# Edge-attribute prefetch in the message-sum phase: semaphore handshake between the sync queue and the tensor engine

A Trainium2 kernel in raw Bass, reviewed for correctness before it was run.

## The reference

~~~python
import numpy as np
import jax
import jax.numpy as jnp
def _softmax(x, axis=-1):
    return jax.nn.softmax(x, axis=axis)
def _gelu(x):
    return jax.nn.gelu(x, approximate=True)
def _silu(x):
    return jax.nn.silu(x)
def _sigmoid(x):
    return jax.nn.sigmoid(x)
def _layernorm(x, axis=-1, eps=1e-05):
    m = jnp.mean(x, axis=axis, keepdims=True)
    v = jnp.var(x, axis=axis, keepdims=True)
    return (x - m) / jnp.sqrt(v + eps)
def _scatter_add(tgt, idx, src, axis=0):
    return tgt.at[idx].add(src)
def _segment_sum(src, seg, n):
    return jax.ops.segment_sum(src, seg, n)
kernel_name = 'mk_gnn_preln_d4_gnn_r8_098d6d'
def setup_inputs(seed: int=0):
    np.random.seed(seed)
    _w = jnp.asarray
    def _rec_inputs():
        import jax
        import jax.numpy as jnp
        _gk = jax.random.key(seed)
        x = -0.000202 + 1 * jax.random.normal(jax.random.fold_in(_gk, 1), (6250, 64), jnp.float32)
        src = jax.random.randint(jax.random.fold_in(_gk, 2), (200000,), 0, 6250, jnp.int32)
        dst = jnp.minimum((6250 * jax.random.uniform(jax.random.fold_in(_gk, 3), (200000,)) ** 2.0).astype(jnp.int32), 49999)
        _o = jnp.argsort(dst, stable=True)
        src = src[_o]
        dst = dst[_o]
        edge_attr_32 = -5.16925e-05 + 1.00005 * jax.random.normal(jax.random.fold_in(_gk, 13), (200000, 32), jnp.float32)
        edge_attr_64 = -9.77346e-05 + 0.999888 * jax.random.normal(jax.random.fold_in(_gk, 14), (200000, 64), jnp.float32)
        edge_weight = jax.random.uniform(jax.random.fold_in(_gk, 16), (200000,), jnp.float32, 0.0, 0.999998)
        return (x, src, dst, edge_attr_32, edge_attr_64, edge_weight)
    x, src, dst, edge_attr_32, edge_attr_64, edge_weight = _rec_inputs()
    def _L0_gnn_setup():
        import jax, jax.numpy as jnp
        import numpy as np
        N_NODES = 12500
        N_EDGES = 400000
        EDGE_OUT = 32
        HID = 128
        NODE_OUT = 64
        N_GRAPHS = 16
        key = jax.random.key(seed)
        ks = jax.random.split(key, 9)
        x = jax.random.normal(ks[0], (N_NODES, 64), dtype=jnp.float32)
        edge_index = jax.random.randint(ks[1], (2, N_EDGES), 0, N_NODES, dtype=jnp.int64)
        edge_attr = jax.random.normal(ks[2], (N_EDGES, EDGE_OUT), dtype=jnp.float32)
        u = jax.random.normal(ks[3], (N_GRAPHS, 1), dtype=jnp.float32)
        batch = jnp.sort(jax.random.randint(ks[4], (N_NODES,), 0, N_GRAPHS, dtype=jnp.int64))
        d_in = 3 * EDGE_OUT + 1
        W1 = jax.random.normal(ks[5], (d_in, HID), dtype=jnp.float32) / np.sqrt(d_in)
        b1 = jnp.zeros((HID,), dtype=jnp.float32)
        W2 = jax.random.normal(ks[6], (HID, NODE_OUT), dtype=jnp.float32) / np.sqrt(HID)
        b2 = jnp.zeros((NODE_OUT,), dtype=jnp.float32)
        return {'x': x, 'edge_index': edge_index, 'edge_attr': edge_attr, 'u': u, 'batch': batch, 'W1': W1, 'b1': b1, 'W2': W2, 'b2': b2}
    _L0_gnn_all = _L0_gnn_setup()
    _L0_gnn_in = {k: v for k, v in _L0_gnn_all.items() if k in ('u', 'W1', 'b1', 'W2', 'b2')}
    del _L0_gnn_all
    def _L1_gnn_setup():
        import jax, jax.numpy as jnp
        import numpy as np
        N_NODES = 12500
        N_EDGES = 200000
        D_FEAT = 64
        EMB_DIM = 64
        def _norm_by_degree(x, degree):
            return x * jax.lax.rsqrt(jnp.maximum(degree.astype(x.dtype), 1.0))[:, None]
        key = jax.random.key(seed)
        k1, k2, k3, k4 = jax.random.split(key, 4)
        x = jax.random.normal(k1, (N_NODES, D_FEAT), dtype=jnp.float32)
        senders = jax.random.randint(k2, (N_EDGES,), 0, N_NODES, dtype=jnp.int32)
        receivers = jax.random.randint(k3, (N_EDGES,), 0, N_NODES, dtype=jnp.int32)
        W = jax.random.normal(k4, (2 * D_FEAT, EMB_DIM), dtype=jnp.float32) * (1.0 / np.sqrt(2 * D_FEAT))
        b = jnp.zeros((EMB_DIM,), dtype=jnp.float32)
        return {'x': x, 'senders': senders, 'receivers': receivers, 'W': W, 'b': b}
    _L1_gnn_all = _L1_gnn_setup()
    _L1_gnn_in = {k: v for k, v in _L1_gnn_all.items() if k in ('W', 'b')}
    del _L1_gnn_all
    def _L2_gnn_setup():
        import jax, jax.numpy as jnp
        import numpy as np
        N_NODES = 6250
        N_EDGES = 100000
        D_FEAT = 64
        key = jax.random.key(seed)
        k1, k2, k3 = jax.random.split(key, 3)
        x = jax.random.normal(k1, (N_NODES, D_FEAT), dtype=jnp.float32)
        edge_index = jax.random.randint(k2, (2, N_EDGES), 0, N_NODES, dtype=jnp.int64)
        edge_weight = jax.random.uniform(k3, (N_EDGES,), dtype=jnp.float32)
        eps = jnp.zeros((1,), dtype=jnp.float32)
        return {'x': x, 'edge_index': edge_index, 'edge_weight': edge_weight, 'eps': eps}
    _L2_gnn_all = _L2_gnn_setup()
    _L2_gnn_in = {k: v for k, v in _L2_gnn_all.items() if k in ('eps',)}
    del _L2_gnn_all
    def _L3_gnn_setup():
        import jax, jax.numpy as jnp
        import numpy as np
        N = 6250
        E = 100000
        H = 64
        R = 2
        def _gru_cell(x, h, w_ih, b_ih, w_hh, b_hh):
            gi = x @ w_ih.T + b_ih
            gh = h @ w_hh.T + b_hh
            i_r, i_z, i_n = jnp.split(gi, 3, axis=1)
            h_r, h_z, h_n = jnp.split(gh, 3, axis=1)
            r = jax.nn.sigmoid(i_r + h_r)
            z = jax.nn.sigmoid(i_z + h_z)
            n = jnp.tanh(i_n + r * h_n)
            return (1.0 - z) * n + z * h
        key = jax.random.key(seed)
        ks = jax.random.split(key, 10)
        s = 1.0 / np.sqrt(H)
        return {'hv': jax.random.normal(ks[0], (N, H), jnp.float32), 'he': jax.random.normal(ks[1], (E, H), jnp.float32), 'src': jax.random.randint(ks[2], (E,), 0, N, jnp.int32), 'dst': jax.random.randint(ks[3], (E,), 0, N, jnp.int32), 'w_msg': jax.random.uniform(ks[4], (R, 2 * H, 3 * H), jnp.float32, -s, s), 'b_msg': jax.random.uniform(ks[5], (R, 2 * H), jnp.float32, -s, s), 'w_ih': jax.random.uniform(ks[6], (R, 3 * H, 2 * H), jnp.float32, -s, s), 'w_hh': jax.random.uniform(ks[7], (R, 3 * H, H), jnp.float32, -s, s), 'b_ih': jax.random.uniform(ks[8], (R, 3 * H), jnp.float32, -s, s), 'b_hh': jax.random.uniform(ks[9], (R, 3 * H), jnp.float32, -s, s)}
    _L3_gnn_all = _L3_gnn_setup()
    _L3_gnn_in = {k: v for k, v in _L3_gnn_all.items() if k in ('w_msg', 'b_msg', 'w_ih', 'w_hh', 'b_ih', 'b_hh')}
    del _L3_gnn_all
    return {'x': x, 'src': src, 'dst': dst, 'edge_attr_32': edge_attr_32, 'edge_attr_64': edge_attr_64, 'edge_weight': edge_weight, 'L0_gnn_u': _L0_gnn_in['u'], 'L0_gnn_W1': _L0_gnn_in['W1'], 'L0_gnn_b1': _L0_gnn_in['b1'], 'L0_gnn_W2': _L0_gnn_in['W2'], 'L0_gnn_b2': _L0_gnn_in['b2'], 'L1_gnn_W': _L1_gnn_in['W'], 'L1_gnn_b': _L1_gnn_in['b'], 'L2_gnn_eps': _L2_gnn_in['eps'], 'L3_gnn_w_msg': _L3_gnn_in['w_msg'], 'L3_gnn_b_msg': _L3_gnn_in['b_msg'], 'L3_gnn_w_ih': _L3_gnn_in['w_ih'], 'L3_gnn_w_hh': _L3_gnn_in['w_hh'], 'L3_gnn_b_ih': _L3_gnn_in['b_ih'], 'L3_gnn_b_hh': _L3_gnn_in['b_hh']}
def reference(x, src, dst, edge_attr_32, edge_attr_64, edge_weight, L0_gnn_u, L0_gnn_W1, L0_gnn_b1, L0_gnn_W2, L0_gnn_b2, L1_gnn_W, L1_gnn_b, L2_gnn_eps, L3_gnn_w_msg, L3_gnn_b_msg, L3_gnn_w_ih, L3_gnn_w_hh, L3_gnn_b_ih, L3_gnn_b_hh):
    import jax
    import jax.numpy as jnp
    def _L0_gnn_ref(x, edge_index, edge_attr, u, batch, W1, b1, W2, b2):
        import jax, jax.numpy as jnp
        import numpy as np
        N_NODES = 12500
        N_EDGES = 400000
        EDGE_OUT = 32
        HID = 128
        NODE_OUT = 64
        N_GRAPHS = 16
        N = x.shape[0]
        row = edge_index[0]
        seg_sum = jax.ops.segment_sum(edge_attr, row, num_segments=N)
        seg_max = jax.ops.segment_max(edge_attr, row, num_segments=N)
        cnt = jax.ops.segment_sum(jnp.ones((edge_attr.shape[0], 1), edge_attr.dtype), row, num_segments=N)
        seg_mean = seg_sum / jnp.maximum(cnt, 1.0)
        seg_max = jnp.where(cnt > 0, seg_max, 0.0)
        h = jnp.concatenate([seg_sum, seg_max, seg_mean, u[batch]], axis=1)
        h = jax.nn.relu(h @ W1 + b1)
        return h @ W2 + b2
    def _L1_gnn_ref(x, senders, receivers, W, b):
        import jax, jax.numpy as jnp
        import numpy as np
        N_NODES = 12500
        N_EDGES = 200000
        D_FEAT = 64
        EMB_DIM = 64
        def _norm_by_degree(x, degree):
            return x * jax.lax.rsqrt(jnp.maximum(degree.astype(x.dtype), 1.0))[:, None]
        n = x.shape[0]
        all_nodes = jnp.arange(n, dtype=senders.dtype)
        s = jnp.concatenate([senders, all_nodes])
        r = jnp.concatenate([receivers, all_nodes])
        ones = jnp.ones_like(s)
        deg_s = jax.ops.segment_sum(ones, s, num_segments=n)
        deg_r = jax.ops.segment_sum(ones, r, num_segments=n)
        xn = _norm_by_degree(x, deg_s)
        summed = jax.ops.segment_sum(xn[s], r, num_segments=n)
        mean = summed / jnp.maximum(deg_r.astype(x.dtype), 1.0)[:, None]
        x_updated = _norm_by_degree(mean, deg_r)
        combined = jnp.concatenate([x, x_updated], axis=-1)
        return combined @ W + b
    def _L2_gnn_ref(x, edge_index, edge_weight, eps):
        import jax, jax.numpy as jnp
        import numpy as np
        N_NODES = 6250
        N_EDGES = 100000
        D_FEAT = 64
        row, col = (edge_index[0], edge_index[1])
        w = jnp.where(row != col, edge_weight, jnp.zeros_like(edge_weight))
        msgs = w[:, None] * x[col]
        agg = jax.ops.segment_sum(msgs, row, num_segments=x.shape[0])
        return (1.0 + eps[0]) * x + agg
    def _L3_gnn_ref(hv, he, src, dst, w_msg, b_msg, w_ih, w_hh, b_ih, b_hh):
        import jax, jax.numpy as jnp
        import numpy as np
        N = 6250
        E = 100000
        H = 64
        R = 2
        def _gru_cell(x, h, w_ih, b_ih, w_hh, b_hh):
            gi = x @ w_ih.T + b_ih
            gh = h @ w_hh.T + b_hh
            i_r, i_z, i_n = jnp.split(gi, 3, axis=1)
            h_r, h_z, h_n = jnp.split(gh, 3, axis=1)
            r = jax.nn.sigmoid(i_r + h_r)
            z = jax.nn.sigmoid(i_z + h_z)
            n = jnp.tanh(i_n + r * h_n)
            return (1.0 - z) * n + z * h
        n_nodes = hv.shape[0]
        for t in range(R):
            msg_in = jnp.concatenate([hv[dst], hv[src], he], axis=1)
            e_act = msg_in @ w_msg[t].T + b_msg[t]
            a = jax.ops.segment_sum(e_act, dst, num_segments=n_nodes)
            hv = _gru_cell(a, hv, w_ih[t], b_ih[t], w_hh[t], b_hh[t])
        return hv
    edge_index = jnp.stack([src, dst])
    batch0 = jnp.zeros((6250,), jnp.int32)
    h = jnp.maximum(_layernorm(x, axis=-1), 0.0)
    x = x + _L0_gnn_ref(h, edge_index, edge_attr_32, L0_gnn_u, batch0, L0_gnn_W1, L0_gnn_b1, L0_gnn_W2, L0_gnn_b2)
    h = jnp.maximum(_layernorm(x, axis=-1), 0.0)
    x = x + _L1_gnn_ref(h, src, dst, L1_gnn_W, L1_gnn_b)
    h = jnp.maximum(_layernorm(x, axis=-1), 0.0)
    x = x + _L2_gnn_ref(h, edge_index, edge_weight, L2_gnn_eps)
    h = jnp.maximum(_layernorm(x, axis=-1), 0.0)
    x = x + _L3_gnn_ref(h, edge_attr_64, src, dst, L3_gnn_w_msg, L3_gnn_b_msg, L3_gnn_w_ih, L3_gnn_w_hh, L3_gnn_b_ih, L3_gnn_b_hh)
    return x
_drawn_inputs = setup_inputs
def setup_inputs(seed=0):
    import zlib
    import numpy as np
    out = dict(_drawn_inputs(seed))
    spreads = {'L0_gnn_b1': (0.0, 0.1), 'L0_gnn_b2': (0.0, 0.1), 'L1_gnn_b': (0.0, 0.1)}
    factors = {'L3_gnn_w_hh': 3.446, 'L3_gnn_b_ih': 23.776, 'L3_gnn_b_hh': 26.227}
    for name, (base, spread) in spreads.items():
        noise = np.random.default_rng([zlib.crc32(name.encode()), seed]).standard_normal(out[name].shape)
        drawn = base * np.exp(spread * noise) if base else spread * noise
        out[name] = jnp.asarray(drawn.astype(out[name].dtype))
    for name, factor in factors.items():
        out[name] = (out[name] * factor).astype(out[name].dtype)
    return out
~~~

## The kernel before

This version failed with a semaphore race:

~~~text
SemaphoreRace: PE (I-12506) waits for semaphore $120 attr_in0_112 >= 16, which can be met by SP (I-12756) (incremented it to 16) and also by SP (I-12756) (incremented it to 32): on hardware the wait may pass after either.
~~~

Parts that the change does not touch are left out, as marked.

~~~python
from contextlib import ExitStack
import concourse.bass as bass
from concourse import mybir
from concourse.alu_op_type import AluOpType as ALU
F32 = mybir.dt.float32
BF16 = mybir.dt.bfloat16
FP16 = mybir.dt.float16
I32 = mybir.dt.int32
ACT = mybir.ActivationFunctionType
AX_X = mybir.AxisListType.X
PE, DVE, ACTE = mybir.EngineType.PE, mybir.EngineType.DVE, mybir.EngineType.Activation
SPE = mybir.EngineType.SP
P = 128
N = 6250
E = 200000
EP = 125
NT = E // EP
D = 64
DA = 32
HID = 128
HI = -(-N // P)
W = 8
KEYW = HI * W
NWIN = 800
WGRP = 4
SLAB_W = 40
NSLAB = NWIN // SLAB_W
SLAB = SLAB_W * W
SPAN = 2 * SLAB
NPAD = NWIN * W
NB = NPAD // P
HGRP = 16
TPAD = NT + WGRP
RU = 16
RG = RU // 2
WT = NWIN * RU // NT
QUAD = 4
NG = NT // RG
ROW = DA + 3
TB = -(-NT // P)
TLAST = NT - (TB - 1) * P
KB = -(-NWIN // P)
GT = 16
SG = 2 * HI
ST = SG * GT
SBLK = -(-ST // P)
STAIL = ST - (SBLK - 1) * P
DUMMY = HI * P - 1
RING = 8
VT = 4
SW = 64
WB = P // SW
SHIFT = SW.bit_length() - 1
HUGE = 3.0e38
KEY_SCALE = 1.0 / 8
RANGES = "the ranges are worked out within the tiles"
class Scope(ExitStack):
# ... lines 58 to 62 left out
    def sb(self, name, shape, dt):
        return self.enter_context(self.nc.sbuf_tensor(name + self.turn, shape, dt))
    def ps(self, name, shape, dt=F32):
        return self.enter_context(self.nc.psum_tensor(name + self.turn, shape, dt))
    def sem(self, name):
        Scope.made += 1
        handle = self.nc.alloc_semaphore(f"{name}_{Scope.made}")
# ... lines 70 to 191 left out
def count_sources(nc, g):
    with Scope(nc) as s:
# ... lines 194 to 222 left out
        def _(pe):
            pe.sem_inc(oh_used, 2)
            nc.tensor.matmul(hist[:, :], g["zerob"][:, 0:P], g["zerob"][:, 0:HI], start=True, stop=True)
            with pe.Fori(0, NG // 2) as i:
# ... lines 227 to 236 left out
def rank_and_build(nc, g, edge_attr_32, sorted_rows, slabs):
    with Scope(nc) as s:
# ... lines 239 to 285 left out
        MOST = NWIN * NT
        RING = 2 * SLAB_W // WT
        attr_in, scattered = (attr0, attr1), (scattered0, scattered1)
        attrs = edge_attr_32.rearrange("(p j) c -> p (j c)", p=EP)
        ALL = 16 * RG
        @block.sync
        def _(sp):
            sp.sem_inc(slab_free, RING)
            with sp.Fori(0, NG // 2 // RING) as r:
                for k in range(2):
                    with sp.Fori(0, RING // 2) as m:
                        i = r * RING + k * (RING // 2) + m
                        for h in range(2):
                            sp.wait_ge(rows_ready, 2 * i + h + 1)
                            sp.dma_start(attr[:, h].rearrange("p j c -> p (j c)"),
                                         attrs[:, bass.ds((2 * i + h) * RG * DA, RG * DA)]).then_inc(attr_in[h], 16)
                    n = r * 2 + k
                    sp.wait_ge(copied, n * SLAB_W + SLAB_W + 2)
# ... lines 304 to 306 left out
                    sp.wait_ge(stored[k], r * 16 + 16)
                    sp.sem_inc(slab_free, RING // 2)
        @block.gpsimd
        def _(pool):
            with pool.Fori(0, NG // 2) as i:
                for h in range(2):
                    pool.wait_ge(places_ready, 2 * i + h + 1)
                    pool.wait_ge(rows_ready, 2 * i + h + 3)
                    pool.sem_inc(pool_turns, 1)
                    for u in range(RG):
                        pool.indirect_dma_start(sorted_rows[:, :],
# ... lines 318 to 322 left out
        def _(dve):
# ... lines 324 to 357 left out
            dve.wait_ge(iota_ready, 1)
            dve.sem_inc(placed, 4)
            lo_hi(0, 0)
            mask(0, 0)
# ... lines 362 to 383 left out
        def _(act):
            act.sem_inc(rows_ready, 2)
            def lo_rows(n, h, q):
                act.wait_ge(turned_ready, n + 1)
# ... lines 388 to 396 left out
            def turn(i, k, first):
                before, _ = load_ranges(nc, g["win_table"], ACTE, i * WT, WT, MOST)
                act.wait_ge(slab_free, i + 1)
                for h in range(2):
                    n = 2 * i + h
                    for u in range(RG):
# ... lines 403 to 406 left out
                        if u == 7:
                            act.wait_ge(attr_in[h], 16 * (i + 1))
                            if not first:
                                act.wait_ge(scattered[h], ALL * i)
# ... lines 411 to 423 left out
        def _(pe):
            pe.sem_inc(count_rows_ready, 1)
            def turn(n, h):
                pe.wait_ge(oh_ready, n + 1)
# ... lines 428 to 452 left out
            def window(i, j, before):
# ... lines 454 to 456 left out
                with pe.Fori(before[j], before[j + 1]) as v:
# ... lines 458 to 463 left out
                    last.then_inc(used, 1)
            pe.sem_inc(used, 2)
            pe.sem_inc(copied, 2)
            nc.tensor.matmul(running[:, :], g["ident"][:, :], g["start"][:, 0:HI], start=True, stop=True)
            turn(0, 0)
# ... lines 469 to 481 left out
def scan_sorted(nc, g, sorted_rows, scanned, carries):
    J = 160
    STEPS = NT // J
    with Scope(nc) as s:
# ... lines 486 to 527 left out
        def _(dve):
# ... lines 529 to 563 left out
            step(nc.vector.tensor_tensor_scan(state[DA:2 * DA, 1:EP], keep[DA:2 * DA, 0:EP - 1],
                                              turned_carry[DA:2 * DA, 0:EP - 1], 0.0, ALU.mult, ALU.add))
            nc.vector.sem_inc(shifted, 1)
            dve.wait_ge(pe_done, 2)
            nc.vector.tensor_copy(carry_in[:, :], ps_in[:, :]).then_inc(carried, 1)
# ... lines 569 to 576 left out
def kept_sorted(nc, ctx, g):
    for name in ("src_sorted", "dst_sorted", "w_sorted"):
        g[name] = ctx.enter_context(nc.sbuf_tensor(name, [EP, NT], F32))
# ... lines 580 to 614 left out
def find_ranges(nc, g, scratch):
    Q = KB + 1
    ROWLEN = Q * P
    with Scope(nc) as s:
# ... lines 619 to 661 left out
        def _(dve):
# ... lines 663 to 675 left out
            for q in range(Q):
# ... lines 677 to 679 left out
                for x, c in ((up, 0), (down, 1)):
                    step(nc.vector.tensor_tensor_reduce(out=meets2[:, :], in0=meets[:, :], in1=x[:, :], scale=1.0,
                                                        scalar=0.0, op0=ALU.mult, op1=ALU.max,
                                                        accum_out=ends[:, c, q:q + 1]))
            dve.sem_inc(ends_ready, 1)
            dve.wait_ge(turned_ready, 1)
            nc.vector.tensor_copy(turned_sb[:, :, :], spread[0:Q, 0, 0:2 * P].rearrange("q (c p) -> q c p", c=2)
# ... lines 687 to 727 left out
def sum_over_sources(nc, turn, slabs, parts, sums):
    PH = 7
    PIECES = HI // PH
    BLOCKS = SPAN // P
    TURNS = NPAD // SPAN
    PART = 3 * D + 1
    with Scope(nc, turn) as s:
# ... lines 735 to 754 left out
        def _(pe):
            pe.sem_inc(piece_used, PIECES)
            pe.sem_inc(copied, BLOCKS)
            with pe.Fori(0, TURNS) as n:
                for k in range(PIECES):
# ... lines 760 to 771 left out
                pe.wait_ge(block_ready, n * BLOCKS + BLOCKS)
                pe.sem_inc(piece_used, 1)
        @block.scalar
        def _(act):
            act.sem_inc(added, 2)
            with act.Fori(0, TURNS // 2) as i:
                for c in range(2 * BLOCKS):
# ... lines 779 to 809 left out
def edge_statistics_layer(nc, g, scanned, carries, sorted_keys, x_in, u, w1, b1, w2, b2):
    NF = 3 * DA
    with Scope(nc) as s:
# ... lines 813 to 849 left out
        CH = -(-HI // 4)
        OC = -(-HI // 8)
        KQ = -(-SBLK // 4)
# ... lines 853 to 994 left out
def kept(nc, ctx, g):
# ... lines 996 to 1004 left out
    ):
        g[name] = ctx.enter_context(nc.sbuf_tensor(name, shape, dt))
def kept_to_rank(nc, ctx, g):
    for name, shape, dt in (("winbase", [P, NWIN], F32), ("mkeys", [EP, TPAD], F32), ("lo_tiles", [EP, TPAD], BF16),
                            ("sdw", [EP, NT, 3], F32), ("lo", [EP, NT + RG], FP16), ("hi", [EP, NT + RG], FP16),
                            ("iota_rg", [P, P, RG], FP16)):
        g[name] = ctx.enter_context(nc.sbuf_tensor(name, shape, dt))
def normalise(nc, g, turn, h, parts=None, by_degree=None):
    with Scope(nc, turn) as s:
# ... lines 1014 to 1021 left out
        def _(dve):
            step = Serial(dve, dve_step)
            def roots():
                dve.sem_inc(var_ready, 1)
                dve.wait_ge(root_ready, 1)
            if by_degree is not None:
# ... lines 1028 to 1041 left out
def convolution_layer(nc, g, slabs, w, b):
    CH = -(-HI // 4)
# ... lines 1044 to 1055 left out
            both = s.sb("conv_both", [P, HI, 2 * D], F32)
            ht = s.sb("conv_ht", [P, 2, 512], F32)
            turned = [s.ps(f"conv_turned{k}", [P, 512]) for k in range(2)]
            own = [s.ps(f"conv_own{k}", [P, 4, D]) for k in range(2)]
            loaded = s.sem("loaded")
            deg_ready = s.sem("deg_ready")
            root_ready = s.sem("root_ready")
            both_ready = s.sem("both_ready")
            turned_ready = s.sem("turned_ready")
            turned_copied = s.sem("turned_copied")
            ready = s.sem("products_ready")
            added = s.sem("added")
            dve_step = s.sem("dve_step")
            block = s.block()
            x = g["x"]
            @block.sync
            def _(sp):
                sp.dma_start(w_sb[:, :], w).then_inc(loaded, 16)
                sp.dma_start(b_row[:, :], b.unsqueeze(0).broadcast_to([P, D])).then_inc(loaded, 16)
            @block.tensor
            def _(pe):
                def turn(c):
                    if c >= 2:
                        pe.wait_ge(turned_copied, c - 1)
                    for a in range(min(4, HI - 4 * c)):
                        last = nc.tensor.transpose(turned[c % 2][:, a * P:(a + 1) * P], both[:, 4 * c + a, :],
                                                   g["ident"][:, :])
                    last.then_inc(turned_ready, 1)
                pe.wait_ge(both_ready, 1)
                turn(0)
                pe.wait_ge(loaded, 2 * 16)
                for c in range(CH):
                    if c + 1 < CH:
                        turn(c + 1)
                    pe.wait_ge(turned_copied, c + 1)
                    if c >= 2:
                        pe.wait_ge(added, c - 1)
                    for a in range(min(4, HI - 4 * c)):
                        last = nc.tensor.matmul(own[c % 2][:, a, :], ht[:, c % 2, a * P:(a + 1) * P], w_sb[:, :],
                                                start=True, stop=True)
                    last.then_inc(ready, 1)
            @block.scalar
            def _(act):
                act.wait_ge(deg_ready, 1)
                nc.scalar.activation(factor[:, :], deg[:, :], ACT.Sqrt).then_inc(root_ready, 1)
                for c in range(CH):
                    n = min(4, HI - 4 * c) * P
                    act.wait_ge(turned_ready, c + 1)
                    if c >= 2:
                        act.wait_ge(ready, c - 1)
                    nc.scalar.copy(ht[:, c % 2, 0:n], turned[c % 2][:, 0:n]).then_inc(turned_copied, 1)
            @block.vector
            def _(dve):
                step = Serial(dve, dve_step)
                columns = sums[:, 0:HI * (D + 1)].rearrange("p (b f) -> p b f", f=D + 1)
                mean = both[:, :, D:2 * D]
                nc.vector.tensor_scalar(deg[:, :], columns[:, :, D], 1.0, None, ALU.add).then_inc(deg_ready, 1)
                step(nc.vector.tensor_copy(both[:, :, 0:D], h[:, :, :]))
                step(nc.vector.tensor_tensor(mean, h[:, :, :], wide(rs[:, :]), ALU.mult))
                step(nc.vector.tensor_tensor(mean, mean, columns[:, :, 0:D], ALU.add))
                dve.wait_ge(root_ready, 1)
                step(nc.vector.tensor_tensor(factor[:, :], factor[:, :], deg[:, :], ALU.mult))
                step(nc.vector.reciprocal(factor[:, :], factor[:, :]))
                nc.vector.tensor_tensor(mean, mean, wide(factor[:, :]), ALU.mult).then_inc(both_ready, 1)
                dve.wait_ge(loaded, 2 * 16)
                step(nc.vector.tensor_tensor(x[:, :, :], x[:, :, :], b_row[:, :].unsqueeze(1).broadcast_to([P, HI, D]),
                                             ALU.add))
                for c in range(CH):
                    n = min(4, HI - 4 * c)
                    blocks = slice(4 * c, 4 * c + n)
                    dve.wait_ge(ready, c + 1)
                    nc.vector.tensor_tensor(x[:, blocks, :], x[:, blocks, :], own[c % 2][:, 0:n, :], ALU.add
                                            ).then_inc(added, 1)
def sum_messages(nc, g, table, agg, edge_attr_64):
    MOST = NB * NT
    HALF = HGRP // 2
    with Scope(nc) as s:
        got = s.sb("gathered_rows", [P, RING * GT * D], F32)
        hot_src = [s.sb(f"hot_src{j}", [P, SW], F32) for j in range(VT)]
        attr = s.sb("attr_rows", [EP, 2 * HGRP * (D + 1)], F32)
        attr_tiles = attr[:, :].rearrange("e (t f) -> e t f", f=D + 1)
        hot = s.sb("block_hot", [EP, HGRP, P], F32)
        iota_b = s.ps("iota_block", [P, P])
        total = s.ps("block_total", [P, D + 1])
        ps_agg = [s.ps(f"ps_agg{w}", [SW, D]) for w in range(WB)]
        gathered = [s.sem(f"gathered{b}") for b in range(RING)]
        landed = s.sem("landed")
        iota_ready = s.sem("iota_ready")
        hot_ready = s.sem("hot_ready")
        hot_used = s.sem("hot_used")
        agg_copied = s.sem("agg_copied")
        pool_turns = s.sem("pool_turns")
        sp_turns = s.sem("sp_turns")
        consts = s.sem("block_consts")
        attr_in = [s.sem(f"attr_in{b}") for b in range(2)]
        made = s.sem("made")
        used = s.sem("used")
        copied = s.sem("copied")
        block = s.block()
        attr_rows = edge_attr_64.rearrange("(t e) f -> e t f", e=EP)
        LANDED = 16 * GT
        FREE = GT * RING + VT
        def visits(engine, i):
            _, v = nc.values_load_multi_w_load_instructions(g["src_table"][0:1, bass.ds(i * WB, WB + 1)],
                                                            engines=[engine], min_val=0, max_val=E // (VT * P),
                                                            skip_runtime_bounds_check_because=RANGES)
            return [x & 1023 for x in v]
        @block.gpsimd
        def _(pool):
            for n in range(SG):
                k = n % RING
                if n >= RING:
                    _, v = nc.values_load_multi_w_load_instructions(g["turn_table"][0:1, n:n + 1],
                                                                    engines=[mybir.EngineType.Pool], min_val=0,
                                                                    max_val=HI * WB - 1,
                                                                    skip_runtime_bounds_check_because=RANGES)
                    pool.wait_ge(hot_used, GT * n + VT * (v[0] & 127) + GT + VT)
                    pool.sem_inc(pool_turns, 1)
                for j in range(GT):
                    t = n * GT + j
                    pool.indirect_dma_start(got[:, (k * GT + j) * D:(k * GT + j + 1) * D], None, table[:, :],
                                            bass.IndirectOffsetOnAxis(ap=g["dst_rows"][:, t:t + 1], axis=0)
                                            ).then_inc(gathered[k], 16)
                if n:
                    pool.wait_ge(gathered[(n - 1) % RING], LANDED * ((n - 1) // RING + 1))
                pool.sem_inc(landed, 1)
            pool.wait_ge(gathered[(SG - 1) % RING], LANDED * ((SG - 1) // RING + 1))
            pool.sem_inc(landed, 1)
        @block.scalar
        def _(act):
            with act.Fori(0, HI) as i:
                v = visits(ACTE, i)
                for w in range(WB):
                    rows = slice(w * SW, (w + 1) * SW)
                    act.wait_ge(hot_used, (v[w + 1] + i * WB + w + 1) * VT + FREE)
                    nc.scalar.copy(agg[rows, bass.ds(i * D, D)], ps_agg[w][:, :]).then_inc(agg_copied, 1)
                before, _ = load_ranges(nc, g["blk_table"], ACTE, i, 1, MOST)
                act.wait_ge(used, before[1] * HGRP + 2 * HGRP)
                nc.scalar.copy(g["attr_sum"][:, bass.ds(i * (D + 1), D + 1)], total[:, :]).then_inc(copied, 1)
        @block.vector
        def _(dve):
            nc.vector.memset(attr_tiles[:, :, D:D + 1], 1.0).then_inc(consts, 1)
            nc.vector.tensor_copy(iota_b[:, :], g["iota"][:, 0:P]).then_inc(iota_ready, 1)
            with dve.Fori(0, HI) as i:
                v = visits(DVE, i)
                dve.wait_ge(iota_ready, i + 1)
                for w in range(WB):
                    with dve.Fori(v[w], v[w + 1] + 1) as q:
                        t = nc.s_assert_within(q * VT, 0, ST - VT, skip_runtime_bounds_check_because=RANGES)
                        n = q + i * WB + w
                        for j in range(VT):
                            dve.wait_ge(hot_used, n * VT + FREE - VT + j + 1)
                            nc.vector.tensor_scalar(hot_src[j][:, :], iota_b[:, w * SW:(w + 1) * SW],
                                                    g["src_rows"][:, bass.ds(t + j, 1)],
                                                    g["w_rows"][:, bass.ds(t + j, 1)],
                                                    ALU.is_equal, ALU.mult).then_inc(hot_ready, 1)
                before, offset = load_ranges(nc, g["blk_table"], DVE, i, 1, MOST)
                with dve.Fori(before[0], before[1]) as n:
                    t = nc.s_assert_within(n * HGRP - offset[0], 0, NT - HGRP, skip_runtime_bounds_check_because=RANGES)
                    for j in range(HGRP):
                        dve.wait_ge(used, n * HGRP + HGRP + j + 1)
                        nc.vector.tensor_scalar(hot[:, j, :], iota_b[0:EP, :], g["dkey"][:, bass.ds(t + j, 1)], None,
                                                ALU.is_equal).then_inc(made, 1)
                nc.vector.tensor_scalar(iota_b[:, :], iota_b[:, :], float(P), None, ALU.add).then_inc(iota_ready, 1)
        @block.tensor
        def _(pe):
            pe.sem_inc(used, 2 * HGRP)
            pe.sem_inc(copied, 1)
            pe.sem_inc(agg_copied, WB)
            pe.sem_inc(hot_used, FREE)
            with pe.Fori(0, HI) as i:
                v = visits(PE, i)
                for w in range(WB):
                    rows = slice(w * SW, (w + 1) * SW)
                    pe.wait_ge(agg_copied, i * WB + w + 1)
                    nc.tensor.matmul(ps_agg[w][:, :], g["zerob"][:, 0:SW], g["zerob"][:, 0:D], start=True, stop=True)
                    with pe.Fori(v[w], v[w + 1] + 1) as q:
                        n = q + i * WB + w
                        pe.wait_ge(landed, (q >> 2) + 2)
                        for j in range(VT):
                            pe.wait_ge(hot_ready, n * VT + j + 1)
                            nc.tensor.matmul(ps_agg[w][:, :], hot_src[j][:, :],
                                             got[:, bass.ds(((q & (RING * GT // VT - 1)) * VT + j) * D, D)],
                                             start=False, stop=True, skip_group_check=True).then_inc(hot_used, 1)
                before, _ = load_ranges(nc, g["blk_table"], PE, i, 1, MOST)
                pe.wait_ge(copied, i + 1)
                nc.tensor.matmul(total[:, :], g["zerob"][0:EP, 0:P], g["zerob"][0:EP, 0:D + 1], start=True, stop=True)
                with pe.Fori(before[0], before[1]) as n:
                    for j in range(HGRP):
                        if j % HALF == 0:
                            pe.wait_ge(attr_in[j // HALF], n * 16 + 16)
                        pe.wait_ge(made, n * HGRP + j + 1)
                        nc.tensor.matmul(total[:, :], hot[:, j, :],
                                         attr[:, bass.ds(((n & 1) * HGRP + j) * (D + 1), D + 1)],
                                         start=False, stop=True, skip_group_check=True).then_inc(used, 1)
        @block.sync
        def _(sp):
            sp.wait_ge(consts, 1)
            with sp.Fori(0, HI) as i:
                before, offset = load_ranges(nc, g["blk_table"], SPE, i, 1, MOST)
                with sp.Fori(before[0], before[1]) as n:
                    t = nc.s_assert_within(n * HGRP - offset[0], 0, NT - HGRP, skip_runtime_bounds_check_because=RANGES)
                    for k in range(2):
                        sp.wait_ge(used, n * HGRP + (k + 1) * HALF)
                        sp.sem_inc(sp_turns, 1)
                        sp.dma_start(attr_tiles[:, bass.ds((n & 1) * HGRP + k * HALF, HALF), 0:D],
                                     attr_rows[:, bass.ds(t + k * HALF, HALF), :]).then_inc(attr_in[k], 16)
def weighted_layer(nc, g, table, eps, edge_attr_64):
    with Scope(nc) as keep:
        h = keep.sb("weighted_h", [P, HI, D], F32)
        agg = keep.sb("weighted_agg", [P, HI * D], F32)
        normalise(nc, g, "_weighted", h)
        with Scope(nc) as s:
            stored = s.sem("table_stored")
            block = s.block()
            @block.sync
            def _(sp):
                sp.dma_start(table[:, :].rearrange("(b p) f -> p b f", p=P), h[:, :, :]).then_inc(stored, 16)
                sp.wait_ge(stored, 16)
        sum_messages(nc, g, table, agg, edge_attr_64)
        with Scope(nc) as s:
            factor = s.sb("one_eps", [P, 1], F32)
            loaded = s.sem("loaded")
            dve_step = s.sem("dve_step")
            block = s.block()
            x = g["x"]
            @block.sync
            def _(sp):
                sp.dma_start(factor[:, :], eps.unsqueeze(0).broadcast_to([P, 1])).then_inc(loaded, 16)
            @block.vector
            def _(dve):
                step = Serial(dve, dve_step)
                step(nc.vector.tensor_tensor(x[:, :, :], x[:, :, :], agg[:, :].rearrange("p (b f) -> p b f", f=D), ALU.add))
                dve.wait_ge(loaded, 16)
                step(nc.vector.tensor_scalar(factor[:, :], factor[:, :], 1.0, None, ALU.add))
                step(nc.vector.scalar_tensor_tensor(x[:, :, :], h[:, :, :], factor[:, 0:1], x[:, :, :], ALU.mult,
                                                    ALU.add))
def split_features(nc, parts, h):
    with Scope(nc) as s:
        rest = s.sb("split_rest", [P, HI, D], F32)
        dve_step = s.sem("dve_step")
        block = s.block()
        @block.vector
        def _(dve):
            split_three(Serial(dve, dve_step), nc, parts, rest[:, :, :], h[:, :, :])
def turn_weights(nc, g, w_msg, b_msg, w_ih, w_hh, b_ih, b_hh, weights):
    with Scope(nc) as s:
        msg = s.sb("msg_nat", [P, 2, 3 * D + 1], F32)
        inp = s.sb("in_nat", [P, 2, 2, P], F32)
        hid = s.sb("hid_nat", [P, 2, 3, D + 1], F32)
        bias = s.sb("hid_bias", [P, 2], F32)
        turned = [[s.ps(f"weights_turned{t}_{k}", [P, 2, P]) for k in range(4)] for t in range(2)]
        cleared = s.sem("cleared")
        loaded = s.sem("loaded")
        nat_ready = s.sem("nat_ready")
        turned_ready = s.sem("turned_ready")
        copied = s.sem("copied")
        block = s.block()
        G = 2 * D
        def load(queue, t):
            queue.dma_start(msg[:, t, 0:3 * D], w_msg[t, :, :]).then_inc(loaded, 16)
            queue.dma_start(msg[:, t, 3 * D:3 * D + 1], b_msg[t, :].unsqueeze(1)).then_inc(loaded, 16)
            queue.dma_start(inp[:, t, 0, :], w_ih[t, 0:G, :]).then_inc(loaded, 16)
            queue.dma_start(inp[0:D, t, 1, :], w_ih[t, G:3 * D, :]).then_inc(loaded, 16)
            queue.dma_start(hid[:, t, 0, 0:D], w_hh[t, 0:G, :]).then_inc(loaded, 16)
            queue.dma_start(hid[:, t, 0, D:D + 1], b_hh[t, 0:G].unsqueeze(1)).then_inc(loaded, 16)
            queue.dma_start(bias[:, t:t + 1], b_ih[t, 0:G].unsqueeze(1)).then_inc(loaded, 16)
            queue.dma_start(hid[0:D, t, 2, 0:D], w_hh[t, G:3 * D, :]).then_inc(loaded, 16)
            queue.dma_start(hid[0:D, t, 2, D:D + 1], b_hh[t, G:3 * D].unsqueeze(1)).then_inc(loaded, 16)
            queue.wait_ge(cleared, 1)
            queue.dma_start(hid[0:D, t, 1, D:D + 1], b_ih[t, G:3 * D].unsqueeze(1)).then_inc(loaded, 16)
        @block.sync
        def _(sp):
            load(sp, 0)
        @block.scalar
        def _(act):
            load(act, 1)
        @block.vector
        def _(dve):
            nc.vector.memset(hid[:, :, 1, :], 0.0).then_inc(cleared, 1)
            dve.wait_ge(loaded, 20 * 16)
            for t in range(2):
                nc.vector.tensor_tensor(hid[:, t, 0, D:D + 1], hid[:, t, 0, D:D + 1], bias[:, t:t + 1], ALU.add
                                        ).then_inc(nat_ready, 1)
            for t in range(2):
                w_ds, we, w_in, w_hid = weights[t]
                bank = turned[t]
                dve.wait_ge(turned_ready, t + 1)
                nc.vector.tensor_copy(w_ds[:, :], bank[0][:, 0, :])
                nc.vector.tensor_copy(we[:, :], bank[1][0:D + 1, 0, :])
                nc.vector.tensor_copy(w_in[:, 0:G], bank[1][:, 1, :])
                nc.vector.tensor_copy(w_in[:, G:3 * D], bank[2][:, 0, 0:D])
                nc.vector.tensor_copy(w_hid[:, 0:G], bank[2][0:D + 1, 1, :])
                nc.vector.tensor_copy(w_hid[:, G:3 * D], bank[3][0:D + 1, 0, 0:D])
                nc.vector.tensor_copy(w_hid[:, 3 * D:4 * D], bank[3][0:D + 1, 1, 0:D]).then_inc(copied, 1)
        @block.tensor
        def _(pe):
            ident, half = g["ident"][:, :], g["ident"][0:D, 0:D]
            for t in range(2):
                bank = turned[t]
                pe.wait_ge(nat_ready, t + 1)
                nc.tensor.transpose(bank[0][:, 0, :], msg[:, t, 0:2 * D], ident)
                nc.tensor.transpose(bank[1][0:D + 1, 0, :], msg[:, t, 2 * D:3 * D + 1], ident)
                nc.tensor.transpose(bank[1][:, 1, :], inp[:, t, 0, :], ident)
                nc.tensor.transpose(bank[2][:, 0, 0:D], inp[0:D, t, 1, :], half)
                nc.tensor.transpose(bank[2][0:D + 1, 1, :], hid[:, t, 0, :], ident)
                nc.tensor.transpose(bank[3][0:D + 1, 0, 0:D], hid[0:D, t, 1, :], half)
                nc.tensor.transpose(bank[3][0:D + 1, 1, 0:D], hid[0:D, t, 2, :], half).then_inc(turned_ready, 1)
def gated_update(nc, g, t, h, sums, w_ds, we, w_in, w_hid):
    CH = -(-HI // 4)
    PAIRS = -(-HI // 2)
    with Scope(nc, f"_round{t}") as s:
        scaled = s.sb("scaled_h", [P, 2, 4, 2 * D], F32)
        ht = s.sb("gru_ht", [D + 1, 2, 512], F32)
        ct = s.sb("gru_ct", [P, 2, 512], F32)
        et = s.sb("gru_et", [D + 1, 2, 512], F32)
        at = s.sb("gru_at", [P, 2, 512], F32)
        rz = s.sb("gru_rz", [P, 2, 2, 2 * D], F32)
        new = s.sb("gru_new", [P, 2, 2, D], F32)
        diff = s.sb("gru_diff", [P, 2, D], F32)
        ps_h = s.ps("ps_ht", [D, 4, P])
        ps_c = s.ps("ps_ct", [P, 4, P])
        ps_e = s.ps("ps_et", [D + 1, 4, P])
        ps_a = s.ps("ps_at", [P, 512])
        gates = [s.ps(f"ps_gates{k}", [P, 2, 4 * D]) for k in range(4)]
        scaled_ready = s.sem("scaled_ready")
        turned_ready = s.sem("turned_ready")
        copied_act = s.sem("copied_act")
        copied_dve = s.sem("copied_dve")
        sum_ready = s.sem("sum_ready")
        sum_copied = s.sem("sum_copied")
        gates_ready = s.sem("gates_ready")
        rz_ready = s.sem("rz_ready")
        pre_ready = s.sem("pre_ready")
        new_ready = s.sem("new_ready")
        updated = s.sem("updated")
        dve_step = s.sem("dve_step")
        ones_ready = s.sem("ones_ready")
        block = s.block()
        def blocks(c):
            return min(4, HI - 4 * c)
        def pairs(c):
            return range(2 * c, min(2 * c + 2, PAIRS))
        def paired(p):
            return min(2, HI - 2 * p)
        @block.tensor
        def _(pe):
            def turn(c):
                pe.wait_ge(scaled_ready, c + 1)
                if c:
                    pe.wait_ge(copied_act, c)
                    pe.wait_ge(copied_dve, c)
                for a in range(blocks(c)):
                    b = 4 * c + a
                    nc.tensor.transpose(ps_h[:, a, :], h[:, b, :], g["ident"][:, :])
                    nc.tensor.transpose(ps_e[:, a, :], g["attr_sum"][:, b * (D + 1):(b + 1) * (D + 1)],
                                        g["ident"][:, :])
                    last = nc.tensor.transpose(ps_c[:, a, :], scaled[:, c % 2, a, :], g["ident"][:, :])
                last.then_inc(turned_ready, 1)
            turn(0)
            pe.wait_ge(ones_ready, 1)
            for c in range(CH):
                if c + 1 < CH:
                    turn(c + 1)
                n = blocks(c) * P
                pe.wait_ge(copied_act, c + 1)
                pe.wait_ge(copied_dve, c + 1)
                if c:
                    pe.wait_ge(sum_copied, c)
                nc.tensor.matmul(ps_a[:, 0:n], w_ds[:, :], ct[:, c % 2, 0:n], start=True, stop=False)
                nc.tensor.matmul(ps_a[:, 0:n], we[:, :], et[:, c % 2, 0:n], start=False, stop=True
                                 ).then_inc(sum_ready, 1)
                pe.wait_ge(sum_copied, c + 1)
                for p in pairs(c):
                    if p >= 4:
                        pe.wait_ge(pre_ready, p - 3)
                    for k in range(paired(p)):
                        col = (2 * (p % 2) + k) * P
                        nc.tensor.matmul(gates[p % 4][:, k, :], ht[:, c % 2, col:col + P], w_hid[:, :], start=True,
                                         stop=True)
                        last = nc.tensor.matmul(gates[p % 4][:, k, 0:3 * D], at[:, c % 2, col:col + P], w_in[:, :],
                                                start=False, stop=True, skip_group_check=True)
                    last.then_inc(gates_ready, 1)
        @block.scalar
        def _(act):
            def copy(c):
                n = blocks(c)
                act.wait_ge(turned_ready, c + 1)
                if c >= 2:
                    act.wait_ge(gates_ready, 2 * c - 2)
                for out, bank, rows in ((ht, ps_h, D), (et, ps_e, D + 1)):
                    last = nc.scalar.copy(out[0:rows, c % 2, 0:n * P].rearrange("p (a b) -> p a b", b=P), bank[:, 0:n, :])
                last.then_inc(copied_act, 1)
            def gate(p):
                act.wait_ge(gates_ready, p + 1)
# ... lines 1451 to 1550 left out
def gnn_kernel(nc, x, src, dst, edge_attr_32, edge_attr_64, edge_weight, u, w1, b1, w2, b2, conv_w, conv_b, eps,
# ... lines 1552 to 1554 left out
    slabs = nc.dram_tensor("slabs", [NSLAB // 2, P, HI * SPAN], BF16)
    scratch = nc.dram_tensor("range_rows", [2, KB + 1, P], F32)
    sorted_rows = nc.dram_tensor("sorted_rows", [E, ROW], F32)
    scanned = nc.dram_tensor("scanned", [E, D], F32)
    carries = nc.dram_tensor("carries", [EP, D], F32)
    table = nc.dram_tensor("feature_table", [HI * P, D], F32)
    sorted_keys = nc.dram_tensor("sorted_keys", [3, ST * P], F32)
    with ExitStack() as ctx:
# ... lines 1563 to 1576 left out
        g["attr_sum"] = ctx.enter_context(nc.sbuf_tensor("attr_sum", [P, NB * (D + 1)], F32))
        weighted_layer(nc, g, table, eps, edge_attr_64)
        gated_layer(nc, g, slabs, w_msg, b_msg, w_ih, w_hh, b_ih, b_hh, out)
_INS = ['x', 'src', 'dst', 'edge_attr_32', 'edge_attr_64', 'edge_weight', 'L0_gnn_u', 'L0_gnn_W1', 'L0_gnn_b1',
        'L0_gnn_W2', 'L0_gnn_b2', 'L1_gnn_W', 'L1_gnn_b', 'L2_gnn_eps', 'L3_gnn_w_msg', 'L3_gnn_b_msg',
        'L3_gnn_w_ih', 'L3_gnn_w_hh', 'L3_gnn_b_ih', 'L3_gnn_b_hh']
_OUTS = [((N, D), 'float32')]
def kernel(**inputs):
# ... lines 1585 to 1590 left out
    for name in _INS:
        a = _np.ascontiguousarray(inputs[name])
        arrays[f"in_{name}_dram"] = a
        args.append(nc.dram_tensor(f"in_{name}_dram", a.shape, _mybir.dt.from_np(a.dtype), kind="ExternalInput").ap())
    for i, (shape, dtype) in enumerate(_OUTS):
        dt = _mybir.dt.from_np(_np.dtype(dtype))
        args.append(nc.dram_tensor(f"out_{i}_dram", shape, dt, kind="ExternalOutput").ap())
# ... lines 1598 to 1601 left out
~~~

## The change

The message-sum phase streams edge-attribute tiles into a double buffer, with one completion semaphore per half of a group of sixteen tiles. The change keeps at most one load in flight per semaphore, so each value of `attr_in[k]` stands for exactly one landed load. The sync engine primes both semaphores with 16 and, before issuing load `n`, waits for load `n-1` of the same half. The tensor engine's threshold moves up by the same 16.

~~~diff
--- before.py
+++ after.py
@@ -1242,22 +1242,26 @@
                 nc.tensor.matmul(total[:, :], g["zerob"][0:EP, 0:P], g["zerob"][0:EP, 0:D + 1], start=True, stop=True)
                 with pe.Fori(before[0], before[1]) as n:
                     for j in range(HGRP):
                         if j % HALF == 0:
-                            pe.wait_ge(attr_in[j // HALF], n * 16 + 16)
+                            pe.wait_ge(attr_in[j // HALF], n * 16 + 32)
                         pe.wait_ge(made, n * HGRP + j + 1)
                         nc.tensor.matmul(total[:, :], hot[:, j, :],
                                          attr[:, bass.ds(((n & 1) * HGRP + j) * (D + 1), D + 1)],
                                          start=False, stop=True, skip_group_check=True).then_inc(used, 1)
         @block.sync
         def _(sp):
             sp.wait_ge(consts, 1)
+            for k in range(2):
+                sp.sem_inc(attr_in[k], 16)
             with sp.Fori(0, HI) as i:
                 before, offset = load_ranges(nc, g["blk_table"], SPE, i, 1, MOST)
                 with sp.Fori(before[0], before[1]) as n:
                     t = nc.s_assert_within(n * HGRP - offset[0], 0, NT - HGRP, skip_runtime_bounds_check_because=RANGES)
                     for k in range(2):
                         sp.wait_ge(used, n * HGRP + (k + 1) * HALF)
+                        sp.sem_inc(sp_turns, 1)
+                        sp.wait_ge(attr_in[k], n * 16 + 16)
                         sp.sem_inc(sp_turns, 1)
                         sp.dma_start(attr_tiles[:, bass.ds((n & 1) * HGRP + k * HALF, HALF), 0:D],
                                      attr_rows[:, bass.ds(t + k * HALF, HALF), :]).then_inc(attr_in[k], 16)
 def weighted_layer(nc, g, table, eps, edge_attr_64):
~~~

## The check

The check is the build for the chip, then a run in the instruction-level simulator with its race detector on. The run must end, and the outputs must be finite and agree with the reference within bounds. The ways it can end:

A. it passes
B. a data race: two accesses to the same memory (SBUF, PSUM or DRAM) that nothing orders, a PSUM bank conflict among them
C. a semaphore race: a wait that different increments can meet, or an increment or clear that is not ordered with a wait and can change what the wait sees
D. deadlock or hang: instructions wait on each other for ever, whether the build finds the cycle, the simulator stops, or the run times out
E. NaN or inf turns up in an output or on the way
F. wrong values: finite, but they differ from the reference by more than the check allows
G. a read of memory that was never written or still holds another tile's data, or an access out of bounds
H. the build refuses the kernel: no space, an operand or instruction that the hardware rules do not allow, or a check of the builder such as low-precision accumulation
I. the chip stops the program with an error

## The review, before the run

**The earlier fault.** `attr` holds two groups of tiles and `used` starts at `2 * HGRP`. SP could therefore issue loads `n=0` and `n=1` of half 0 back to back, both counting on `attr_in[0]`. The Trainium skill's DMA page says that two DMAs in flight on one semaphore can fill each other's count. That is the reported race at `>= 16`.

**Counts after the change.**
- `sp.sem_inc(attr_in[k], 16)` sets the value to 16 before any load.
- For `n=0`, SP waits for `n * 16 + 16` = 16. Only its own earlier increment can meet this, since no load is out yet.
- Load 0 raises the value to 32, and PE waits for `n * 16 + 32` = 32.
- For `n=1`, SP waits for 32, which only load 0 can supply. Load 1 then raises the value to 48 and PE waits for 48.
- In general load `n` takes the value from `16n+16` to `16n+32`.
- PE may lag until load `n+1` has also counted. That increment is still ordered after load `n` through SP's wait and program order, so PE's wait has one earliest cause.
- Both halves have their own semaphore and the same arithmetic.
- `n` is the running visit count that SP, PE and DVE all take from `blk_table`. The block loop does not restart it.

**Buffer reuse.** Load `(n,k)` overwrites half `k` of visit `n-2`. With the initial 32, `sp.wait_ge(used, n * HGRP + (k + 1) * HALF)` means that `(n-2)*16 + (k+1)*8` matmuls are done, which is exactly the last reader. The ones column comes from the DVE memset. SP waits for `consts` before its first load, so PE gets that order through `attr_in`.

**Deadlock.** SP's new wait depends only on a load it has already issued. PE's wait for visit `n` depends on a load that needs PE progress only through visit `n-2`. No cycle appears.

**End of scope.** PE waits for the last load of each half, so no load is left in flight. `sp_turns` has no waiter visible, so a second increment per turn is harmless.

**Other semaphores in this phase.**
- `gathered[k]`: Pool waits for all `16*GT` of turn `n-1` before it goes past turn `n`. Reuse eight turns later is ordered, and only full totals are waited on.
- `landed`: it reaches `T+2` after turn `T` has landed, which matches `(q >> 2) + 2`.
- `hot_used` against the gather ring: the last reader of turn `n-8` gives `16(n-8)+16+4w+132` = `16n+4w+20`, which is Pool's threshold.
- `hot_src[j]`: the DVE wait equals completion of visit `n-1`, slot `j`.
- `hot[:, j, :]`: the wait `n * HGRP + HGRP + j + 1` on `used` equals the same slot of visit `n-1`.
- `agg_copied` and `copied`: primed with `WB` and 1, and each wait matches the previous copy of that accumulator.

**PSUM.** `ps_agg`, `total` and `iota_b` are untouched. In the earlier run PE got through block 0's windows before the reported wait, so a bank conflict there would probably have shown already. In `gated_update` the eight PSUM tensors fill the eight banks, and each `gates` half finishes its pair of matmuls before the next `start=True`.

**Numerics.** The same tiles are multiplied in the same order, so values do not change.

**Least trusted place.** The priming `sp.sem_inc(attr_in[k], 16)` puts an engine increment on a semaphore that DMAs also count. The skill's DMA rules advise a dedicated semaphore that is 0 at first DMA use. SP's program order puts the 16 before every load, and all thresholds stay multiples of 16. The arithmetic therefore holds unless a builder rule forbids the mix. The second doubt is coverage. The earlier run stopped at visit 0, so the rest of this phase and the gated layer, part of it not shown, have no evidence from that run.

Chances: A 68%, B 5%, C 12%, D 3%, E 1%, F 4%, G 2%, H 4%, I 1%.

Forecast: A

## The result

The version failed with a data race.

~~~text
RaceCondition: Single-core race (core 0)
WRITE(iota_block) without proper synchronization with prior op READ(iota_block) which is DVE instruction #8719, but this WRITE is only synchronized with DVE instructions through #8703.
Prior Instruction I-12286 : DVE TensorScalarPtr out=[dt.float32@block_hot_set+1920:[[2048, 125], [1, 128]]] in=[dt.float32@iota_block_set:[[128, 125], [1, 128]], dt.float32@dkey_set:R[DVE_tmp_12291][[1600, 125], [1, 1]]] op0=AluOpType.is_equal reverse0=False op1=AluOpType.bypass reverse1=False apply_transpose=False is_tensor_scalar_addr=False is_scalar_tensor_tensor=False is_tensor_tensor_scan=False negate_second_output=False  update:S[made_114]++1
Current Instruction I-12297 : DVE TensorScalarPtr out=[dt.float32@iota_block_set:[[128, 128], [1, 128]]] in=[dt.float32@iota_block_set:[[128, 128], [1, 128]], 128] op0=AluOpType.add reverse0=False op1=AluOpType.bypass reverse1=False apply_transpose=False is_tensor_scalar_addr=False is_scalar_tensor_tensor=False is_tensor_tensor_scan=False negate_second_output=False  update:S[iota_ready_105]++1
~~~

## The repair

A later version passed the same check. Against the failing version:

~~~diff
--- before.py
+++ after.py
@@ -1210,18 +1210,19 @@
                                                     g["w_rows"][:, bass.ds(t + j, 1)],
                                                     ALU.is_equal, ALU.mult).then_inc(hot_ready, 1)
                 before, offset = load_ranges(nc, g["blk_table"], DVE, i, 1, MOST)
                 with dve.Fori(before[0], before[1]) as n:
                     t = nc.s_assert_within(n * HGRP - offset[0], 0, NT - HGRP, skip_runtime_bounds_check_because=RANGES)
                     for j in range(HGRP):
                         dve.wait_ge(used, n * HGRP + HGRP + j + 1)
                         nc.vector.tensor_scalar(hot[:, j, :], iota_b[0:EP, :], g["dkey"][:, bass.ds(t + j, 1)], None,
                                                 ALU.is_equal).then_inc(made, 1)
+                dve.wait_ge(made, before[1] * HGRP)
                 nc.vector.tensor_scalar(iota_b[:, :], iota_b[:, :], float(P), None, ALU.add).then_inc(iota_ready, 1)
         @block.tensor
         def _(pe):
             pe.sem_inc(used, 2 * HGRP)
             pe.sem_inc(copied, 1)
             pe.sem_inc(agg_copied, WB)
             pe.sem_inc(hot_used, FREE)
             with pe.Fori(0, HI) as i:
                 v = visits(PE, i)
~~~

## Why

**The fault.** `iota_b` is a single PSUM tile that only VectorE touches. In each block VectorE reads it to build `hot_src` and `hot`. It then overwrites it in place with `nc.vector.tensor_scalar(iota_b[:, :], iota_b[:, :], float(P), None, ALU.add).then_inc(iota_ready, 1)`. The next block's reads are ordered after that write by `dve.wait_ge(iota_ready, i + 1)`. The opposite direction, this block's last reads before the write, has no wait of its own.

**The arithmetic.** The only ordering the write inherits over this block's `hot` builds comes from `dve.wait_ge(used, n * HGRP + HGRP + j + 1)` in the loop before it. Let the block's last visit be n = M-1, with slot j = 15.
- That wait asks for `used` >= 16M + 16.
- PE primes `used` with `2 * HGRP` = 32, so the wait proves that 16(M-1) matmuls have finished.
- The last of those is visit M-2, slot 15. It had waited on `made` >= 16(M-1).
- VectorE therefore knows its own work is complete only up to slot 15 of visit M-2. All sixteen `hot` builds of visit M-1 are unconfirmed when the write is issued.

**The message matches.** The prior instruction writes `block_hot_set+1920`, and 1920 / 128 = 15, so it is slot 15. It reads `iota_block_set`. The current instruction adds 128 to the same tile and increments `iota_ready`. The read is #8719 and the write is synchronised only through #8703, which is 16 instructions, or one visit of `HGRP` builds, earlier.

**Relation to the change.** The change did not introduce this. The write and the loop before it are the same in both versions. The earlier run's report names PE's wait for `attr_in0` >= 16, which is visit 0, slot 0. If the run ended with PE at that wait, VectorE's visit 1 had not started, because its first wait needs `used` >= 33. In that case the write was not reached if block 0 has at least two visits. The input's distribution suggests about fourteen: roughly 28,600 edges have a destination below 128, and 16 × 125 edges make one visit. The `attr_in` lines stay in the version that passed, so they removed the semaphore race that had stopped the run.

**The repair.** It adds one line, `dve.wait_ge(made, before[1] * HGRP)`, between the loop and the write. Each `hot` build carries `.then_inc(made, 1)`, so `made` reaches 16M when the last build has completed, and that build's read of `iota_b` is over by then. The wait depends only on instructions VectorE has already issued, so it cannot block on another engine. It supplies the missing read-before-write order and does not merely silence the checker. The version with it passed the same check.

**Not settled.** The message does not say in which block the race was reported. The `hot_src` reads come earlier in program order. They are covered if a wait on a later VectorE instruction also orders the earlier ones, as the wording "through #8703" suggests. The distribution makes such a block unlikely, and no run isolates that case.

## On a chip

Not settled: the Trainium skill's VectorE page measured stale same-engine reads after a write with no semaphore, but it gives no measurement for a write that follows a read, which is the case here. The skill calls VectorE's queue strict FIFO and says a next op that is not held can start early, so the in-place add may follow the last reads harmlessly, but nothing shown proves it. If the write did overtake a read, the affected elements of the one-hot tile would be built from the next block's indices and `attr_sum` could be wrong.

## The review in hindsight

The review stopped short at "`ps_agg`, `total` and `iota_b` are untouched", a true remark followed by the guess that a bank conflict "would probably have shown already". It treated these unchanged tiles as cleared and named no hazard for `iota_b` but a bank conflict. It never asked what orders VectorE's in-place update of `iota_b` after VectorE's own reads.

The needed figure was already in the review: "`hot[:, j, :]`: the wait `n * HGRP + HGRP + j + 1` on `used` equals the same slot of visit `n-1`." That wait is enough for `hot`, which has a slot for each j, but it leaves the last sixteen builds unconfirmed. `iota_b` has one copy and is rewritten straight after the loop. Listing its readers and writer beside that wait would have shown the gap before any run. `iota_ready` is missing from the list of semaphores.

The analysis of `attr_in` held up: no later report names it, and the passing version keeps those lines. The remark that the rest of the phase had no evidence was also right, but B got only 5%.

## What to carry to other kernels

When a fix moves a run past its first failure, check the untouched code behind that point as if it were new, because the earlier run said nothing about it. For a single-copy tile updated in place on one engine, look for a wait that covers the last read before the write as well as one that covers the write before the next read. A ring-reuse wait that lags by one round proves only that the previous round is done, so it does not by itself protect the last round's reads of a shared operand rewritten right after the loop.
